# A change to a kernel

A Trainium2 kernel in raw Bass. Each change is traced through the code before it is run; then its result is given, and at the end why.

## The inputs

From the reference program:

~~~python
kernel_name = 'mk_early_fusion_d2_tok_img256_r4_d71518'
~~~

The reference program's inputs, by name, type and shape:

~~~text
x: float32 [16, 3, 128, 128]
txt: float32 [16, 128, 64]
L0_tok_W: float32 [64, 768]
L0_tok_b: float32 [64]
L0_attn_Wq: float32 [512, 64]
L0_attn_Wk: float32 [64, 64]
L0_attn_Wv: float32 [64, 64]
L0_attn_Wo: float32 [64, 512]
L0_ffn_Wg: float32 [64, 8]
L0_ffn_bg: float32 [8]
L0_ffn_W1: float32 [8, 64, 128]
L0_ffn_b1: float32 [8, 128]
L0_ffn_W2: float32 [8, 128, 64]
L0_ffn_b2: float32 [8, 64]
L1_attn_slow_W: float32 [1296, 64]
L1_attn_out_W: float32 [64, 256]
L1_attn_ln_g: float32 [64]
L1_attn_ln_b: float32 [64]
L1_ffn_attention_mask: float32 [8, 1, 1, 1024]
L1_ffn_wr: float32 [64, 1]
L1_ffn_br: float32 [1]
L1_ffn_w1: float32 [64, 256]
L1_ffn_b1: float32 [256]
L1_ffn_w2: float32 [256, 64]
L1_ffn_b2: float32 [64]
~~~

## The kernel

This version passes the check below. Parts that the changes do not touch are left out, as marked.

~~~python
import concourse.bass as bass
from concourse import mybir
from contextlib import ExitStack
F32 = mybir.dt.float32
F32R = mybir.dt.float32r
ALU = mybir.AluOpType
ACT = mybir.ActivationFunctionType
AXL = mybir.AxisListType
IMAGES, CHANNELS, SIDE, PATCH = 16, 3, 128, 16
GRID = SIDE // PATCH
D = 64
SEQ = GRID * GRID + 128
P = 128
TILES = IMAGES * SEQ // P
HEADS = 8
PAIRS = HEADS // 2
EXPERTS, HIDDEN = 8, 128
DH = 32
UNITS = 12
BOTH = 2 * UNITS
ROW = BOTH * DH
FFN_HIDDEN = 256
KEPT = SEQ // 2 - 1
EPS = 1e-5
def token_mixer_kernel(nc, x, txt, tok_W, tok_b, Wq, Wk, Wv, Wo, Wg, bg, W1, b1, W2, b2, slow_W, out_W,
                       ln_g, ln_b, wr, br, w1, fb1, w2, fb2, out):
    ctx = ExitStack()
    with ctx:
        ps = ctx.enter_context(nc.psum_tensor("ps", [P, 8, 512], F32))
        class Place:
            def __init__(self):
                self.stack = ExitStack()
            def __call__(self, name, shape, dtype=F32):
                return self.stack.enter_context(nc.sbuf_tensor(name, shape, dtype))
# ... lines 35 to 37 left out
        xn = sb("xn", [P, TILES, 2, D])
        ident = sb("ident", [P, P])
        stat = sb("stat", [P, 2, TILES])
# ... lines 41 to 45 left out
        tokb_sb = sb("tokb_sb", [P, D])
# ... lines 47 to 70 left out
        slowA = early("slowA", [96, HEADS, D])
        slowB = early("slowB", [66, HEADS, D])
        outW_raw = early("outW_raw", [D, 256])
        b1_raw = early("b1_raw", [EXPERTS, HIDDEN])
        fb1_raw = early("fb1_raw", [2, P])
        embed = Place()
        tokW_raw = embed("tokW_raw", [D, CHANNELS * PATCH * PATCH])
        tokWT = embed("tokWT", [CHANNELS * PATCH, PATCH, D])
        pixels = embed("pixels", [CHANNELS * PATCH, IMAGES * GRID * SIDE])
        embed.stack.close()
        attn = Place()
        cen = attn("cen", [P, TILES, D])[:, :, :]
        sq = attn("sq", [P, TILES, D])[:, :, :]
        Qs = [attn(f"Qs{i}", [P, 12, 2, D], F32R) for i in range(2)]
        probs = [attn(f"probs{i}", [P, 12, SEQ]) for i in range(2)]
        WoS = [attn(f"WoS{i}", [P, 12, D]) for i in range(2)]
        negmax = [attn(f"negmax{i}", [P, 12]) for i in range(2)]
        rowsum = [attn(f"rowsum{i}", [P, 12]) for i in range(2)]
        rinv = attn("rinv", [P, 12])
# ... lines 90 to 107 left out
        KK = fast("keys", [P, IMAGES, ROW])[:, :, :]
        UU = fast("values", [P, IMAGES, ROW])[:, :, :]
        prod = fast("prod", [P, 18, ROW])[:, :, :]
        GRAM_ROWS = [prod[:, 3 * i:3 * i + 3, :] for i in range(2)]
        SUM_ROWS = [prod[:, 6 + 2 * i:8 + 2 * i, :] for i in range(3)]
# ... lines 113 to 116 left out
        OLD_ROWS = xn_flat[:, TILES * D:2 * TILES * D].rearrange("p (t r) -> p t r", r=ROW)
# ... lines 118 to 120 left out
        QE1 = [fast(f"QE1_{i}", [P, UNITS, DH]) for i in range(2)]
        QE2 = fast("QE2", [P, UNITS, DH])
# ... lines 123 to 125 left out
        top = fast("top", [P, UNITS])
        rk_top = fast("rk_top", [P, UNITS])
        ksum = fast("ksum", [P, BOTH])
        qsum = fast("qsum", [P, BOTH])
        hs = [fast(f"hs{i}", [P, UNITS, DH]) for i in range(2)]
# ... lines 131 to 148 left out
        def sem(name):
            return ctx.enter_context(nc.semaphore(name))
        ld_attn, ld_slow, ld_tok, ld_image, ld_text, ld_rep, ld_moe, ld_ffn, ld_bias = (
            sem(n) for n in ("ld_attn", "ld_slow", "ld_tok", "ld_image", "ld_text", "ld_rep", "ld_moe", "ld_ffn", "ld_bias"))
# ... lines 153 to 155 left out
        tokw_ready, tokw_evac, embed_ready = sem("tokw_ready"), sem("tokw_evac"), sem("embed_ready")
        wt_ready, wt_evac, wt2_ready, wt2_evac = sem("wt_ready"), sem("wt_evac"), sem("wt2_ready"), sem("wt2_evac")
        vec = sem("vec")
# ... lines 159 to 170 left out
        proj_ready, raw_ready, rk_in, rk_exp, pre_used, hs_ready, soft_in, soft_exp, hsT_ready, hsT_evac, mixo_ready, mixo_used = (
            sem(n) for n in ("proj_ready", "raw_ready", "rk_in", "rk_exp", "pre_used", "hs_ready", "soft_in",
                             "soft_exp", "hsT_ready", "hsT_evac", "mixo_ready", "mixo_used"))
# ... lines 174 to 176 left out
        keys_ready, gram_prod, gram_used, prod_ready, summed, u_sum, u_evac = (
            sem(n) for n in ("keys_ready", "gram_prod", "gram_used", "prod_ready", "summed", "u_sum", "u_evac"))
# ... lines 179 to 182 left out
        def wait(eng, s, value):
            if not (isinstance(value, int) and value <= 0):
                eng.wait_ge(s, value)
        def in_range(s):
            return not isinstance(s, int) or 0 <= s < IMAGES
        def attention_loop(eng, step):
            for s in range(4):
                step(s, s % 2, s // 2)
            with eng.Fori(2, IMAGES // 2 - 1) as q:
                for e in range(2):
                    step(q * 2 + e, e, q)
            for s in range(IMAGES - 2, IMAGES + 2):
                step(s, s % 2, s // 2)
        class Steps:
            def __init__(self, eng, s):
                self.eng, self.s, self.base, self.n = eng, s, 0, 0
            def then(self, ins):
                ins.then_inc(self.s, 1)
                self.n += 1
                self.eng.wait_ge(self.s, self.base + self.n)
            def count(self, ins):
                ins.then_inc(self.s, 1)
                self.n += 1
        SLOW_BANKS = (0, 1, 4)
        EMASK_BANKS = (5, 6, 7, 0, 5, 6)
        SCALE = float(D // HEADS) ** -0.5
        def chunk(n):
            return (2 * (n // 3) - n % 3) % 3
        def columns(n, half):
            hd, r = 2 * (n // 3) + half, (n % 3 + half) % 3
            return (8 * r + hd - chunk(n)) // 3
        FEATURES = 5 * DH + 2
# ... lines 215 to 217 left out
        HALF_ROW = ROW // 2
        U_BANK, HS_BANK, OUT_BANK = 4, 6, 7
        def bs(a, i):
            return a[:, 6 * i:6 * i + 6, :].rearrange("p (b s) f -> p b s f", s=3)
        def old_chunks(t):
            return 1 if t >= 3 else 0
        def olds_before(t):
            return sum(1 for i in range(t) if old_chunks(i))
        def update_chunks(t):
            return sum_chunks(t) - old_chunks(t)
        def sum_chunks(n):
            return (n + 1) // 2
        def gram_chunks(n):
            return (n + 2) // 3
        def sums_before(t, reading):
            n = sum(update_chunks(i) + sum_chunks(i + 1) for i in range(t))
            return n + update_chunks(t) if reading else n
        def coef_chunks(n):
            return (n + 3) // 4
        def coefs_before(t):
            return sum(coef_chunks(i + 1) for i in range(t))
        def grams_before(t):
            return sum(gram_chunks(i) for i in range(1, t))
        def query_parts(to, i):
            source = ps[:, i % 2, 0:2 * SEQ].rearrange("p (h r u) -> p h r u", h=2, r=3)
            return ((to[:, 3 * i:3 * i + 3, 0, :], source[:, 0, :, :]),
                    (to[:, 3 * i:3 * i + 2, 1, :], source[:, 1, 1:3, :]),
                    (to[:, 3 * i + 2, 1, :], source[:, 1, 0, :]))
        def f32(a):
            return a.bitcast(F32)
        block = ctx.enter_context(nc.Block())
        @block.sync
        def _(sp):
# ... lines 251 to 256 left out
            for half in range(2):
# ... lines 258 to 261 left out
                sp.dma_start(fraw[rows_, FW1:FW1 + FFN_HIDDEN], w1).then_inc(ld_moe, 16)
                sp.dma_start(W2_sb[:, :, half, :], W2.rearrange("e k d -> k e d")).then_inc(ld_moe, 16)
            sp.dma_start(w2_sb[:, :, :], w2.rearrange("(a k) d -> k a d", a=2)).then_inc(ld_ffn, 16)
            out_t = out.rearrange("b s d -> (b s) d").rearrange("(t p) d -> p t d", p=P)
# ... lines 266 to 270 left out
        def _(pool):
# ... lines 272 to 279 left out
            for dst, src in ((bg_sb, bg), (tokb_sb, tok_b), (g_sb, ln_g), (b_sb, ln_b), (br_sb, br), (fb2_sb, fb2)):
                pool.dma_start(dst[:, :], src.partition_broadcast(P)).then_inc(ld_bias, 16)
            pool.wait_ge(mix_used, 2 * IMAGES)
            pool.memset(f32(expert_mask[:, :]), 0.0).then_inc(zero_set, 1)
            def by_unit(a, n):
                return a.unsqueeze(1).to_broadcast([P, n, a.shape[1]])
            def values_and_keys(t):
                pool.wait_ge(beta_ready, t + 1)
                ut = UU[:, t, :].rearrange("p (r d) -> p r d", d=DH)
                pool.tensor_tensor(ut, ut, beta[t % 2][:, :, :].rearrange("p u c -> p (u c)").unsqueeze(2)
                                   .to_broadcast([P, BOTH, DH]), ALU.mult).then_inc(values_ready, 1)
                pool.wait_ge(ksum_ready, t + 1)
                kt = KK[:, t, :].rearrange("p (r d) -> p r d", d=DH)
                pool.tensor_tensor(kt, kt, ksum[:, :].unsqueeze(2).to_broadcast([P, BOTH, DH]), ALU.mult).then_inc(keys_ready, 1)
                pool.wait_ge(keys_ready, t + 1)
            def gram_products(t, c):
                m, n = grams_before(t) + c, min(3, t - 3 * c)
                wait(pool, gram_used, m - 1)
                pool.tensor_tensor(GRAM_ROWS[m % 2][:, 0:n, :], KK[:, 3 * c:3 * c + n, :],
                                   by_unit(KK[:, t, :], n), ALU.mult).then_inc(gram_prod, 1)
            def coef_products(t, c):
                m, n = coefs_before(t) + c, min(4, t + 1 - 4 * c)
                pool.wait_ge(query_ready, t + 1)
                wait(pool, coef_used, m - 1)
                for i in range(n):
                    to = COEF1_ROWS[m % 2][:, i, :].rearrange("p (u d) -> p u d", d=DH)
                    ins = pool.tensor_tensor(to, KK[:, 4 * c + i, :].rearrange("p (u c d) -> p c u d", c=2, d=DH)[:, 0, :, :],
                                             QE1[t % 2][:, :, :], ALU.mult)
                ins.then_inc(coef_prod, 1)
            def old_products(t):
                n = 2 * old_chunks(t)
                pool.wait_ge(old_scaled, olds_before(t + 1))
                pool.wait_ge(u_evac, n - 1)
                pool.wait_ge(u_sum, t - 1)
                pool.tensor_tensor(OLD_ROWS[:, 0:n, :].rearrange("p t (r d) -> p t r d", d=DH),
                                   UU[:, 0:n, :].rearrange("p t (r d) -> p t r d", d=DH),
                                   gram_old[:, 0:n, :].unsqueeze(3).to_broadcast([P, n, BOTH, DH]), ALU.mult)\
                    .then_inc(old_prod, 1)
# ... lines 318 to 344 left out
        def _(act):
            for half in range(2):
                act.dma_start(Wq_raw[:, :, half, :], Wq.rearrange("(h k) c -> k h c", k=D)).then_inc(ld_attn, 16)
                act.dma_start(Wv_raw[:, half, :], Wv).then_inc(ld_attn, 16)
            act.dma_start(Wk_raw[:, :], Wk).then_inc(ld_attn, 16)
            act.dma_start(Wo_raw[:, :], Wo).then_inc(ld_attn, 16)
# ... lines 351 to 358 left out
            tv = txt.rearrange("(q two) s d -> two s q d", two=2)
            act.dma_start(hv[D:P, :, 0, :], tv[0, 0:D, :, :]).then_inc(ld_text, 16)
            act.dma_start(hv[0:D, :, 1, :], tv[0, D:P, :, :]).then_inc(ld_text, 16)
            act.dma_start(hv[:, :, 2, :], tv[1, :, :, :]).then_inc(ld_text, 16)
            act.wait_ge(wt_ready, 1)
            for c in range(2):
# ... lines 365 to 374 left out
            def std(k):
                act.wait_ge(var_ready, k + 1)
                act.activation(stat[:, 1, :], stat[:, 1, :], ACT.Sqrt).then_inc(std_ready, 1)
            def split_xT(k, high):
                for c in range(6):
                    act.wait_ge(tr_ready, 6 * k + c + 1)
                    act.activation(high[:, 512 * c:512 * c + 512], ps[:, c, :], ACT.Copy).then_inc(tr_evac_a, 1)
            std(0)
            split_xT(0, xTH)
            def q_halves(b, e):
                wait(act, score_ready, b * 6 - 6)
                for i in range(PAIRS):
                    act.wait_ge(qp_ready, b * 4 + (i + 1))
                    for to, source in query_parts(Qs[e], i):
                        act.activation(to, source, ACT.Copy).then_inc(q_high, 1)
            def exps(b, e):
                wait(act, gt_ready, b - 1)
                wait(act, wos_ready, b - 1)
                for m in range(6):
                    act.wait_ge(max_ready, b * 6 + m + 1)
                    for s in range(2):
                        n = 2 * m + s
                        act.activation(probs[e][:, n, :], ps[:, 2 + m % 3, SEQ * s:SEQ * s + SEQ], ACT.Exp,
                                       bias=negmax[e][:, n:n + 1], accum_out=rowsum[e][:, n:n + 1]).then_inc(exp_done, 1)
            def evacuate_gt(b):
                act.wait_ge(gt_ready, b + 1)
                wait(act, g_ready, b)
                act.activation(GT01[:, :], ps[:, 6, 0:SEQ], ACT.Copy).then_inc(gt_evac, 1)
                act.activation(GT2[:, :], ps[0:D, 6, SEQ:2 * SEQ], ACT.Copy).then_inc(gt_evac, 1)
            def evacuate_g(b, e):
                act.wait_ge(g_ready, b + 1)
                wait(act, mix_ready, b - 1)
                act.activation(Glo[e][:, :, :], ps[:, 5, SEQ:2 * SEQ], ACT.Copy).then_inc(g_evac, 1)
                act.activation(Ghi[e][:, :, :], ps[0:D, 7, SEQ:2 * SEQ], ACT.Copy).then_inc(g_evac, 1)
            def attention_step(s, e, q):
                if in_range(s - 2):
                    evacuate_g(s - 2, e)
                if in_range(s + 1):
                    q_halves(s + 1, 1 - e)
                if in_range(s):
                    exps(s, e)
                if in_range(s - 1):
                    evacuate_gt(s - 1)
# ... lines 418 to 434 left out
            def gelus(ch, before):
                for e in range(EXPERTS):
                    act.wait_ge(up_ready, ch * 8 + (e + 1))
                    act.wait_ge(down_done, ch * 8 + (e + 1))
                    act.activation(hid[e % 4], ps[:, e % 2, :], ACT.Gelu, bias=b1T[:, e:e + 1]).then_inc(gelu_done, 1)
                    if e == 1 and before:
                        summed_rows(ch - 1)
            def summed_rows(ch):
                act.wait_ge(down_done, ch * 8 + 12)
                act.wait_ge(y_ready, ch + 1)
                act.activation(yT[:, :], ps[0:D, 4, :], ACT.Copy).then_inc(yT_evac, 1)
# ... lines 446 to 454 left out
            def pre(t):
                kt = KK[:, t, :].rearrange("p (u c d) -> p u c d", c=2, d=DH)[:, :, 1, :]
                ut = UU[:, t, :].rearrange("p (u f) -> p u f", f=2 * DH)
                for i in range(2):
                    act.wait_ge(proj_ready, 2 * t + i + 1)
                    act.activation(bs(kt, i), units[:, :, :, 64:96], ACT.Copy).then_inc(raw_ready, 1)
                    act.activation(bs(ut, i), units[:, :, :, 96:160], ACT.Copy).then_inc(raw_ready, 1)
                    wait(act, pre_used, t)
                    act.activation(bs(relu_qk[:, :, :], i), units[:, :, :, 0:64], ACT.Relu).then_inc(raw_ready, 1)
                    act.activation(bs(exp_qk[:, :, :], i), units[:, :, :, 0:64], ACT.Exp).then_inc(raw_ready, 1)
                    wait(act, values_ready, t - 1)
                    act.activation(bs(beta[t % 2][:, :, :], i), units[:, :, :, 160:162], ACT.Exp, scale=-1.0).then_inc(raw_ready, 1)
            def rk_softmax(t):
                act.wait_ge(rk_in, t + 1)
                kt = KK[:, t, :].rearrange("p (u c d) -> p u c d", c=2, d=DH)[:, :, 1, :]
                act.activation(kt, kt, ACT.Exp).then_inc(rk_exp, 1)
            def transposed_state(t):
                act.wait_ge(hsT_ready, t + 1)
                wait(act, mixo_ready, t)
                act.activation(hsT[:, :, 0:P], ps[:, OUT_BANK, 0:2 * P].rearrange("p (c n) -> p c n", c=2), ACT.Copy)\
                   .then_inc(hsT_evac, 1)
                act.activation(hsT[:, :, P:SEQ], ps[:, OUT_BANK, 2 * P:3 * P].rearrange("p (c n) -> p c n", c=2), ACT.Copy)\
                   .then_inc(hsT_evac, 1)
            pre(0)
            rk_softmax(0)
            pre(1)
            for t in range(IMAGES):
                if t:
                    act.wait_ge(soft_in, t)
                    act.activation(QE2[:, :, :], QE2[:, :, :], ACT.Exp).then_inc(soft_exp, 1)
                if t + 1 < IMAGES:
                    rk_softmax(t + 1)
                if t:
                    act.wait_ge(u_sum, t)
                    act.activation(UU[:, t, :].rearrange("p (b r) -> p b r", b=2), ps[:, U_BANK:U_BANK + 2, 0:HALF_ROW],
                                   ACT.Copy).then_inc(u_evac, 1)
                    transposed_state(t - 1)
                if t + 2 < IMAGES:
                    pre(t + 2)
# ... lines 494 to 511 left out
        def _(pe):
            def mm(o, lhsT, rhs, start=True, stop=True):
                return pe.matmul(o, lhsT, rhs, start=start, stop=stop)
            def tr(o, in_):
                k = in_.shape[0]
                return pe.transpose(o, in_, ident[0:k, 0:k])
            def mm_split(o, lhsT, high, low):
                mm(o, lhsT, high, stop=False)
                return mm(o, lhsT, low, start=False)
# ... lines 521 to 526 left out
            for q in range(8):
# ... lines 528 to 532 left out
                if q % 4 == 3:
                    last.then_inc(embed_ready, 1)
            pe.wait_ge(ld_attn, 6 * 16)
            for hd in range(HEADS):
# ... lines 537 to 549 left out
            pe.wait_ge(split_low, 3)
            def transpose_x(k, src, rows_):
                pe.wait_ge(norm_ready, k + 1)
                for t in range(TILES):
                    last = tr(ps[0:rows_, t // 4, P * (t % 4):P * (t % 4) + P], src[:, t])
                    if t % 4 == 3:
                        last.then_inc(tr_ready, 1)
            transpose_x(0, xn, P)
            pe.wait_ge(tr_evac_v, 6)
            def queries(b, i):
                high, low = (x_[:, bass.ds(b * SEQ, SEQ)].rearrange("c (u r) -> c r u", r=3) for x_ in (xTH, xTL))
                wait(pe, qp_evac, b * 12 + (3 * i - 3))
                for k in range(2):
                    last = mm_split(ps[:, i % 2, SEQ * k:SEQ * k + SEQ], Nh[:, 2 * i + k, :], high, low)
                last.then_inc(qp_ready, 1)
            def scores(b, e, m):
                high, low = (x_[:, bass.ds(b * SEQ, SEQ)].rearrange("c (o j) -> c j o", j=3) for x_ in (xTH, xTL))
                pe.wait_ge(qp_evac, b * 12 + (3 * ((2 * m + 1) // 3) + 3))
                wait(pe, exp_done, b * 12 + (2 * m - 4))
                for s in range(2):
                    last = mm_split(ps[:, 2 + m % 3, SEQ * s:SEQ * s + SEQ], Qs[e][:, 2 * m + s, :, :], high, low)
                last.then_inc(score_ready, 1)
            def values(b):
                wait(pe, g_evac, b * 2)
                mm_split(ps[:, 5, 0:SEQ], WvT[:, :], xTH[:, bass.ds(b * SEQ, SEQ)], xTL[:, bass.ds(b * SEQ, SEQ)]).then_inc(v_ready, 1)
            def weigh(b, e, m):
                if m == 0:
                    wait(pe, gt_evac, b * 2)
                    pe.wait_ge(wos_ready, b + 1)
                for j, i in (divmod(2 * m, PAIRS), divmod(2 * m + 1, PAIRS)):
                    o = ps[D:P, 6, 0:SEQ] if j == 1 else ps[0:D, 6, SEQ * (j // 2):SEQ * (j // 2) + SEQ]
                    n = 3 * i + (2 * i - j) % 3
                    last = mm(o, WoS[e][:, n, :], probs[e][:, n, :], start=(i == 0), stop=(i == PAIRS - 1))
                if m == 5:
                    last.then_inc(gt_ready, 1)
            def turn(b):
                pe.wait_ge(v_evac, b * 3 + 3)
                wait(pe, mix_used, b * 2)
                pe.wait_ge(gt_evac, b * 2 + 2)
                mm(ps[:, 5, SEQ:SEQ + P], GT01[:, 0:P], ident[:, :])
                mm(ps[:, 5, SEQ + P:2 * SEQ], GT2[:, 0:P], ident[0:D, 0:D])
                mm(ps[0:D, 7, SEQ:SEQ + P], GT01[:, P:SEQ], ident[:, :])
                mm(ps[0:D, 7, SEQ + P:2 * SEQ], GT2[:, P:SEQ], ident[0:D, 0:D]).then_inc(g_ready, 1)
            def mix(b, e):
                pe.wait_ge(g_evac, b * 2 + 2)
                mm(ps[:, 7, 0:SEQ], Vlo[e][:, :, :], Glo[e][:, :, :], stop=False)
                mm(ps[:, 7, 0:SEQ], Vhi[e][:, :, :], Ghi[e][:, :, :], start=False).then_inc(mix_ready, 1)
# ... lines 597 to 641 left out
            def up(ch, e):
                mm_split(ps[:, e % 2, :], W1s[:, e, :], xTH[:, bass.ds(ch * 512, 512)], xTL[:, bass.ds(ch * 512, 512)])\
                    .then_inc(up_ready, 1)
            def spread_mask(ch, e):
                mm(ps[:, 2 + e % 2, :], pick[:, e, :], expert_mask[:, bass.ds(ch * 512, 512)]).then_inc(spread_ready, 1)
            def down(ch, e):
                if e == 0:
                    pe.wait_ge(yT_evac, ch + 1)
                    mm(ps[:, 4, :], b2_rows[:, :, :], f32(expert_mask[:, bass.ds(ch * 512, 512)]), stop=False)
                mm(ps[:, 4, :], W2_sb[:, e, :, :], hid[e % 4], start=False, stop=(e == EXPERTS - 1)).then_inc(down_done, 1)
            def rows(ch):
                pe.wait_ge(yT_evac, ch + 2)
                pe.wait_ge(y_used, ch + 1)
                for i in range(4):
                    last = mm(ps[:, 5, D * i:D * i + D], yT[:, P * i:P * i + P], ident[0:D, 0:D])
                last.then_inc(y_ready, 1)
            def experts(ch, before, more):
                for e in range(EXPERTS):
                    to, ahead = (ch, e + 2) if e + 2 < EXPERTS else (ch + 1, e + 2 - EXPERTS)
                    pe.wait_ge(gelu_done, ch * 8 + (e + 1))
                    if e + 2 < EXPERTS or more:
                        up(to, ahead)
                    pe.wait_ge(masked, ch * 8 + (e + 1))
                    if e + 2 < EXPERTS or more:
                        spread_mask(to, ahead)
                    down(ch, e)
                    if e == 2 and before:
                        rows(ch - 1)
# ... lines 670 to 718 left out
            def sum_reading(t):
                wait(pe, hs_ready, t)
                for c in range(sum_chunks(t + 1)):
                    m = sums_before(t, True) + c
                    pe.wait_ge(prod_ready, m + 1)
                    n = min(2, t + 1 - 2 * c)
                    for i in range(n):
                        row = SUM_ROWS[m % 3][:, i, :].rearrange("p (u c d) -> p c u d", c=2, d=DH)
                        for memory in range(2):
                            last = mm(ps[:, HS_BANK, 0:HALF_ROW], ident[:, :], row[:, memory, :, :],
                                      start=(c == 0 and i == 0 and memory == 0), stop=(2 * c + i == t and memory == 1))
                    last.then_inc(summed, 1)
# ... lines 731 to 765 left out
            def fup(ch, e):
                for a in range(2):
                    mm_split(ps[:, 2 * e + a, :], fsplit[:, FW1 + P * a:FW1 + P * a + P], xTH3[:, bass.ds(ch * 512, 512)],
                             xTL3[:, bass.ds(ch * 512, 512)]).then_inc(fup_ready, 1)
            def fdown(ch, e, c2):
                pe.wait_ge(fgelu_done, ch * 2 + 2)
                pe.wait_ge(fy_free, c2 * 2 + 1)
                for s in range(4):
                    for a in range(2):
                        last = mm(ps[:, 4 + e, D * s:D * s + D], fhid[e][:, a, P * s:P * s + P], w2_sb[:, a, :],
                                  start=(a == 0), stop=(a == 1))
                last.then_inc(fdown_ready, 1)
# ... lines 778 to 784 left out
            fdown(5, 1, 2)
        @block.vector
        def _(dve):
            st = Steps(dve, vec)
            dve.wait_ge(tokw_ready, 1)
            for c in range(2):
                dve.tensor_copy(tokWT[:, 8 * c:8 * c + 8, :], ps[0:CHANNELS * PATCH, c, :]).then_inc(tokw_evac, 1)
            dve.wait_ge(ld_moe, 10 * 16)
            dve.tensor_copy(fraw[:, FWR:FWR + P], wr_raw[:, :].to_broadcast([P, P])).then_inc(wr_set, 1)
            dve.wait_ge(ld_bias, 6 * 16)
            hv = h[:, :, :].rearrange("p (q r) d -> p q r d", r=3)
            for c in range(2):
                dve.wait_ge(embed_ready, c + 1)
                for half in range(2):
                    s = slice(D * half, D * half + D)
                    st.then(dve.tensor_tensor(hv[s, 4 * c:4 * c + 4, half, :], ps[s, 2 + c, 0:256].rearrange("p (q d) -> p q d", d=D),
                                              tokb_sb[s, :].unsqueeze(1).to_broadcast([D, 4, D]), ALU.add))
            dve.wait_ge(ld_text, 3 * 16)
            def spread(a):
                return a.unsqueeze(2).to_broadcast([P, TILES, D])
            def moments(k, src, cen, sq):
                st.then(dve.tensor_reduce(stat[:, 0, :], src, axis=AXL.X, op=ALU.add))
                st.then(dve.tensor_scalar(stat[:, 0, :], stat[:, 0, :], 1.0 / D, None, ALU.mult))
                st.then(dve.tensor_tensor(cen, src, spread(stat[:, 0, :]), ALU.subtract))
                st.then(dve.tensor_tensor(sq, cen, cen, ALU.mult))
                st.then(dve.tensor_reduce(stat[:, 1, :], sq, axis=AXL.X, op=ALU.add))
                dve.tensor_scalar(stat[:, 1, :], stat[:, 1, :], 1.0 / D, EPS, ALU.mult, ALU.add).then_inc(var_ready, 1)
            def normalise(k, dst, cen):
                dve.wait_ge(std_ready, k + 1)
                st.then(dve.reciprocal(stat[:, 0, :], stat[:, 1, :]))
                scale = spread(stat[:, 0, :])
                for i in range(2 if len(dst.shape) == 4 else 1):
                    st.then(dve.tensor_tensor(dst[:, :, i, :] if len(dst.shape) == 4 else dst, cen, scale, ALU.mult))
            def layer_norm(k, src, dst, cen, sq):
                moments(k, src, cen, sq)
                normalise(k, dst, cen)
            def split_xT(k, seen, high, low):
                for c in range(6):
                    dve.wait_ge(tr_evac_a, seen + c + 1)
                    dve.tensor_tensor(low[:, 512 * c:512 * c + 512], ps[:, c, :], f32(high[:, 512 * c:512 * c + 512]),
                                      ALU.subtract).then_inc(tr_evac_v, 1)
            moments(0, h[:, :, :], cen, sq)
            lo = slice(D, P)
            dve.wait_ge(split_high, 2)
            for c in range(2):
                dve.scalar_tensor_tensor(out=Nh[lo, 4 * c:4 * c + 4, :].rearrange("p h c -> p (h c)"), in0=ps[lo, 4 + c, :],
                                         scalar=SCALE, in1=f32(Nh[lo, 4 * c:4 * c + 4, :].rearrange("p h c -> p (h c)")),
                                         op0=ALU.mult, op1=ALU.subtract).then_inc(split_low, 1)
            dve.wait_ge(split_high, 3)
            dve.wait_ge(wt_evac, 3)
            dve.tensor_tensor(WvT[lo, :], ps[lo, 7, 256:384], f32(WvT[lo, :]), ALU.subtract).then_inc(split_low, 1)
            dve.wait_ge(split_high, 5)
            dve.tensor_tensor(W1s[lo, :, :], W1_raw[lo, :, :], f32(W1s[lo, :, :]), ALU.subtract).then_inc(split_low, 1)
            dve.tensor_tensor(fsplit[lo, :], fraw[lo, :], f32(fsplit[lo, :]), ALU.subtract).then_inc(split_low, 1)
            normalise(0, xn[:, :, :, :], cen)
            dve.sem_inc(norm_ready, 1)
            split_xT(0, 0, xTH, xTL)
            def q_halves(b, e):
                for i in range(PAIRS):
                    dve.wait_ge(q_high, b * 12 + (3 * i + 3))
                    for to, source in query_parts(Qs[e], i):
                        dve.tensor_tensor(to[lo], source[lo], f32(to[lo]), ALU.subtract).then_inc(qp_evac, 1)
            def maxima(b, e):
                wait(dve, exp_done, b * 12 - 12)
                for m in range(6):
                    dve.wait_ge(score_ready, b * 6 + m + 1)
                    dve.tensor_reduce(negmax[e][:, 2 * m:2 * m + 2],
                                      ps[:, 2 + m % 3, 0:2 * SEQ].rearrange("p (h s) -> p h s", h=2), axis=AXL.X,
                                      op=ALU.max, negate=True).then_inc(max_ready, 1)
            def evacuate_v(b, e):
                dve.wait_ge(v_ready, b + 1)
                wait(dve, mix_ready, b - 1)
                for dst, p0, c in ((Vlo[e][0:D, :, :], 0, 0), (Vlo[e][D:P, :, :], D, 1), (Vhi[e][:, :, :], 0, 2)):
                    dve.tensor_copy(dst, ps[p0:p0 + D, 5, D * c:D * c + D].unsqueeze(1).to_broadcast([D, 2, D])).then_inc(v_evac, 1)
            def scale_weights(b, e):
                dve.wait_ge(exp_done, b * 12 + 12)
                wait(dve, wos_ready, b)
                dve.reciprocal(rinv[:, :], rowsum[e][:, :]).then_inc(rinv_set, 1)
                dve.wait_ge(rinv_set, b + 1)
                wait(dve, gt_ready, b - 1)
                dve.tensor_tensor(WoS[e][:, :, :], WoT[:, :, :], rinv[:, :].unsqueeze(2).to_broadcast([P, 12, D]), ALU.mult)\
                   .then_inc(wos_ready, 1)
            def residual(b, q, e):
                dve.wait_ge(mix_ready, b + 1)
                own, other = slice(D * e, D * e + D), slice(D - D * e, P - D * e)
                o = ps[:, 7, 0:SEQ].rearrange("p (j d) -> p j d", j=3)
                a = h[own, bass.ds(q * 3 + e, 2), :]
                dve.tensor_tensor(a, a, o[own, 0:3:2, :], ALU.add).then_inc(mix_used, 1)
                a = h[other, bass.ds(q * 3 + 2 * e, 1), :]
                dve.tensor_tensor(a, a, o[other, 1:2, :], ALU.add).then_inc(mix_used, 1)
            def attention_step(s, e, q):
                if in_range(s - 1):
                    scale_weights(s - 1, 1 - e)
                if in_range(s + 1):
                    q_halves(s + 1, 1 - e)
                if in_range(s):
                    maxima(s, e)
                if in_range(s - 2):
                    residual(s - 2, q - 1, e)
                if in_range(s - 1):
                    evacuate_v(s - 1, 1 - e)
# ... lines 886 to 895 left out
            for a in range(EXPERTS):
                if a:
                    dve.tensor_tensor(beats[:, :, a, 0:a], gate[:, :, 0:a],
                                      gate[:, :, a:a + 1].to_broadcast([P, TILES, a]), ALU.is_ge).then_inc(vec, 1)
                    st.n += 1
                if a < EXPERTS - 1:
                    dve.tensor_tensor(beats[:, :, a, a + 1:], gate[:, :, a + 1:],
                                      gate[:, :, a:a + 1].to_broadcast([P, TILES, EXPERTS - 1 - a]), ALU.is_gt).then_inc(vec, 1)
                    st.n += 1
            dve.wait_ge(vec, st.n)
            st.then(dve.tensor_reduce(mask[:, :, :], beats, axis=AXL.X, op=ALU.add))
            dve.tensor_scalar(mask[:, :, :], mask[:, :, :], 2.0, None, ALU.is_lt).then_inc(mask_ready, 1)
            dve.wait_ge(mask_ready, 1)
            dve.sem_inc(y_used, 1)
            def add_rows(ch):
                dve.wait_ge(y_ready, ch + 2)
                a = h[:, bass.ds(ch * 4, 4), :]
                dve.tensor_tensor(a, a, ps[:, 5, 0:4 * D].rearrange("p (i d) -> p i d", d=D), ALU.add).then_inc(y_used, 1)
            def mask_hidden(ch, before):
                for e in range(EXPERTS):
                    dve.wait_ge(spread_ready, ch * 8 + (e + 1))
                    dve.wait_ge(gelu_done, ch * 8 + (e + 1))
                    dve.tensor_tensor(hid[e % 4], hid[e % 4], ps[:, 2 + e % 2, :], ALU.mult).then_inc(masked, 1)
                    if e == 3 and before:
                        add_rows(ch - 1)
# ... lines 921 to 938 left out
            st.then(dve.memset(QE2[:, :, :], 1.0))
            def over_time(a, n):
                return a.unsqueeze(1).to_broadcast([P, n, a.shape[1]])
            def over_width(a):
                return a.unsqueeze(3).to_broadcast([P, a.shape[1], BOTH, DH])
            def keys_in(t):
                dve.wait_ge(raw_ready, 10 * t + 6)
                kt = KK[:, t, :].rearrange("p (u c d) -> p u c d", c=2, d=DH)
                rk, bt = kt[:, :, 1, :], beta[t % 2]
                st.count(dve.tensor_reduce(rk_top[:, :], rk, axis=AXL.X, op=ALU.max))
                dve.wait_ge(raw_ready, 10 * t + 10)
                st.then(dve.tensor_scalar(bt[:, :, :], bt[:, :, :], 1.0, None, ALU.add))
                dve.tensor_tensor(rk, rk, rk_top[:, :].unsqueeze(2).to_broadcast([P, UNITS, DH]), ALU.subtract).then_inc(rk_in, 1)
                dve.reciprocal(bt[:, :, :], bt[:, :, :]).then_inc(beta_ready, 1)
                st.count(dve.scalar_tensor_tensor(out=kt[:, :, 0, :], in0=exp_qk[:, :, DH:2 * DH], scalar=1.0,
                                                  in1=relu_qk[:, :, DH:2 * DH], op0=ALU.min, op1=ALU.add))
            def query(t):
                wait(dve, coef_prod, coefs_before(t - 1))
                dve.scalar_tensor_tensor(out=QE1[t % 2][:, :, :], in0=exp_qk[:, :, 0:DH], scalar=1.0,
                                         in1=relu_qk[:, :, 0:DH], op0=ALU.min, op1=ALU.add).then_inc(query_ready, 1)
            def keys(t):
                dve.wait_ge(rk_exp, t + 1)
                wait(dve, keys_ready, t)
                dve.wait_ge(query_ready, t + 1)
                dve.sem_inc(pre_used, 1)
                dve.wait_ge(vec, st.n)
                kt = KK[:, t, :].rearrange("p (r d) -> p r d", d=DH)
                st.then(dve.tensor_reduce(ksum[:, :], kt, axis=AXL.X, op=ALU.add))
                dve.reciprocal(ksum[:, :], ksum[:, :]).then_inc(ksum_ready, 1)
            def by_width(a):
                return a.rearrange("p t (r d) -> p t r d", d=DH)
            def gram_sums(t, c):
                m, n = grams_before(t) + c, min(3, t - 3 * c)
                dve.wait_ge(gram_prod, m + 1)
                dve.tensor_reduce(gram[:, 3 * c:3 * c + n, :], by_width(GRAM_ROWS[m % 2][:, 0:n, :]), axis=AXL.X, op=ALU.add)\
                   .then_inc(gram_used, 1)
            def scale_gram(t):
                dve.wait_ge(gram_used, grams_before(t + 1))
                n = 2 * old_chunks(t)
                if n:
                    wait(dve, old_prod, olds_before(t))
                    dve.scalar_tensor_tensor(out=gram_old[:, 0:n, :], in0=gram[:, 0:n, :], scalar=-1.0,
                                             in1=over_time(beta[t % 2][:, :, :].rearrange("p u c -> p (u c)"), n),
                                             op0=ALU.mult, op1=ALU.mult).then_inc(old_scaled, 1)
                gt = gram[:, n:t, :]
                st.then(dve.scalar_tensor_tensor(out=gt, in0=gt, scalar=-1.0,
# ... lines 985 to 988 left out
            def weigh_values(m, first, n, weights):
                wait(dve, summed, m - 2)
                dve.tensor_tensor(by_width(SUM_ROWS[m % 3][:, 0:n, :]), by_width(UU[:, first:first + n, :]),
                                  over_width(weights[:, first:first + n, :]), ALU.mult).then_inc(prod_ready, 1)
            def coef_sums(t, c):
                m, n = coefs_before(t) + c, min(4, t + 1 - 4 * c)
                dve.wait_ge(keys_ready, t + 1)
                dve.wait_ge(vec, st.n)
                k4 = KK[:, 4 * c:4 * c + n, :].rearrange("p t (u c d) -> p t c u d", c=2, d=DH)
                q4 = QE2[:, :, :].unsqueeze(1).to_broadcast([P, n, UNITS, DH])
                st.count(dve.tensor_tensor(COEF2_ROWS[:, 0:n, :].rearrange("p t (u d) -> p t u d", d=DH), k4[:, :, 1, :, :], q4, ALU.mult))
                c4 = coef[:, 4 * c:4 * c + n, :].rearrange("p t (u c) -> p t c u", c=2)
                dve.wait_ge(coef_prod, m + 1)
                dve.tensor_reduce(c4[:, :, 0, :], by_width(COEF1_ROWS[m % 2][:, 0:n, :]), axis=AXL.X, op=ALU.add)\
                   .then_inc(coef_used, 1)
                dve.wait_ge(vec, st.n)
                st.count(dve.tensor_reduce(c4[:, :, 1, :], by_width(COEF2_ROWS[:, 0:n, :]), axis=AXL.X, op=ALU.add))
            def soft(t):
                dve.wait_ge(hs_ready, t + 1)
                st.then(dve.tensor_reduce(top[:, :], hs[t % 2][:, :, :], axis=AXL.X, op=ALU.max))
                dve.tensor_tensor(QE2[:, :, :], hs[t % 2][:, :, :], top[:, :].unsqueeze(2).to_broadcast([P, UNITS, DH]),
                                  ALU.subtract).then_inc(soft_in, 1)
            def add_out(t):
                dve.wait_ge(mixo_ready, t + 1)
                q, e = t // 2, t % 2
                if e == 0:
                    parts = ((slice(0, P), 3 * q, 0), (slice(0, D), 3 * q + 1, D))
                else:
                    parts = ((slice(D, P), 3 * q + 1, 0), (slice(0, P), 3 * q + 2, D))
                for s, tile, c in parts:
                    dve.tensor_tensor(h[s, tile, :], h[s, tile, :], ps[s, OUT_BANK, 3 * P + c:3 * P + c + D], ALU.add)\
                       .then_inc(mixo_used, 1)
# ... lines 1021 to 1023 left out
            def update_chunk(t, c):
                if c < update_chunks(t):
                    first = 2 * (c + old_chunks(t))
                    weigh_values(sums_before(t, False) + c, first, min(2, t - first), gram)
            for t in range(IMAGES):
                more = t + 1 < IMAGES
                update_chunk(t, 0)
                update_chunk(t, 1)
                if t:
                    soft(t - 1)
                if more:
                    keys_in(t + 1)
                    query(t + 1)
                update_chunk(t, 2)
                if t:
                    dve.wait_ge(soft_exp, t)
                for memory, query_ in enumerate((QE1[t % 2], QE2)):
                    st.count(dve.tensor_reduce(qsum[:, memory:BOTH:2], query_[:, :, :], axis=AXL.X, op=ALU.add))
                queries_summed = st.n
                if more:
                    keys(t + 1)
                dve.wait_ge(vec, queries_summed)
                st.count(dve.reciprocal(qsum[:, :], qsum[:, :]))
                for c in range((t + 4) // 4):
                    coef_sums(t, c)
                    update_chunk(t, 2 * c + 3)
                    update_chunk(t, 2 * c + 4)
                dve.wait_ge(vec, st.n)
                dve.wait_ge(coef_used, coefs_before(t + 1))
                ct = coef[:, 0:t + 1, :]
                st.then(dve.tensor_tensor(ct, ct, over_time(qsum[:, :], t + 1), ALU.mult))
# ... lines 1055 to 1073 left out
            for c in range(6):
                dve.wait_ge(wcol_ready, c + 1)
                dve.tensor_scalar(wcols[:, 512 * c:512 * c + 512], ps[:, c, :], br_sb[:, 0:1], None, ALU.add).then_inc(rank_vec, 1)
            dve.wait_ge(rank_vec, 6)
            dve.wait_ge(masks_set, 5)
# ... lines 1079 to 1081 left out
            with dve.Fori(0, IMAGES // 2) as q:
                parts = ((slice(0, P), 0, 0, 0), (slice(0, D), 1, 0, 1), (slice(D, P), 1, 1, 1), (slice(0, P), 2, 1, 2))
                for i, (s, r, e, k) in enumerate(parts):
                    cols = wcols[s, bass.ds(q * 384 + SEQ * e, SEQ)]
                    own = wtok[s, bass.ds(q * 3 + r, 1)]
                    dve.scalar_tensor_tensor(out=tie[s, i, :], in0=cols, scalar=own, in1=earlier[s, k, :],
                                             op0=ALU.is_equal, op1=ALU.mult).then_inc(rank_vec, 1)
                dve.wait_ge(rank_vec, q * 8 + 10)
                for i, (s, r, e, k) in enumerate(parts):
# ... lines 1091 to 1099 left out
            for c in range(3):
                t8 = slice(8 * c, 8 * c + 8)
                st.then(dve.tensor_tensor(fy[:, t8, :], fy[:, t8, :], wkeep[:, t8].unsqueeze(2).to_broadcast([P, 8, D]), ALU.mult))
                dve.tensor_tensor(h[:, t8, :], h[:, t8, :], fy[:, t8, :], ALU.add).then_inc(out_ready, 1)
_INS = ['x', 'txt', 'L0_tok_W', 'L0_tok_b', 'L0_attn_Wq', 'L0_attn_Wk', 'L0_attn_Wv', 'L0_attn_Wo', 'L0_ffn_Wg',
        'L0_ffn_bg', 'L0_ffn_W1', 'L0_ffn_b1', 'L0_ffn_W2', 'L0_ffn_b2', 'L1_attn_slow_W', 'L1_attn_out_W',
        'L1_attn_ln_g', 'L1_attn_ln_b', 'L1_ffn_wr', 'L1_ffn_br', 'L1_ffn_w1', 'L1_ffn_b1', 'L1_ffn_w2', 'L1_ffn_b2']
def kernel(**inputs):
# ... lines 1108 to 1113 left out
    for name in _INS:
        a = _np.ascontiguousarray(inputs[name])
        arrays[f"in_{name}_dram"] = a
        args.append(nc.dram_tensor(f"in_{name}_dram", a.shape, _mybir.dt.from_np(a.dtype), kind="ExternalInput").ap())
    result = nc.dram_tensor("out_0_dram", (IMAGES, SEQ, D), F32, kind="ExternalOutput").ap()
# ... lines 1119 to 1122 left out
~~~

## The check

Each version is built for the chip and then run in the instruction-level simulator with its race detector on. The run must end, and the outputs must be finite and agree with the reference within bounds. A version can fail by a data race, a semaphore race, a deadlock, NaN or inf, wrong values, a read of memory that it has not written, or a refusal by the build. The simulator fills memory that was never written with NaN and refuses most reads of bytes that still belong to an earlier tile.

## Change 1, to the kernel above

~~~diff
--- before.py
+++ after.py
@@ -77,6 +77,8 @@
         tokW_raw = embed("tokW_raw", [D, CHANNELS * PATCH * PATCH])
         tokWT = embed("tokWT", [CHANNELS * PATCH, PATCH, D])
         pixels = embed("pixels", [CHANNELS * PATCH, IMAGES * GRID * SIDE])
+        cen0 = embed("cen0", [P, TILES, D])
+        sq0 = embed("sq0", [P, TILES, D])
         embed.stack.close()
         attn = Place()
         cen = attn("cen", [P, TILES, D])[:, :, :]
@@ -466,8 +468,10 @@
                     act.activation(bs(beta[t % 2][:, :, :], i), units[:, :, :, 160:162], ACT.Exp, scale=-1.0).then_inc(raw_ready, 1)
             def rk_softmax(t):
                 act.wait_ge(rk_in, t + 1)
-                kt = KK[:, t, :].rearrange("p (u c d) -> p u c d", c=2, d=DH)[:, :, 1, :]
-                act.activation(kt, kt, ACT.Exp).then_inc(rk_exp, 1)
+                wait(act, keys_ready, t)
+                for u in range(UNITS):
+                    k2 = KK[:, t, (2 * u + 1) * DH:(2 * u + 2) * DH]
+                    act.activation(k2, k2, ACT.Exp, bias=rk_top[:, u:u + 1], accum_out=ksum[:, 2 * u + 1:2 * u + 2]).then_inc(rk_exp, 1)
             def transposed_state(t):
                 act.wait_ge(hsT_ready, t + 1)
                 wait(act, mixo_ready, t)
@@ -481,7 +485,9 @@
             for t in range(IMAGES):
                 if t:
                     act.wait_ge(soft_in, t)
-                    act.activation(QE2[:, :, :], QE2[:, :, :], ACT.Exp).then_inc(soft_exp, 1)
+                    for u in range(UNITS):
+                        act.activation(QE2[:, u, :], hs[(t - 1) % 2][:, u, :], ACT.Exp, bias=top[:, u:u + 1],
+                                       accum_out=qsum[:, 2 * u + 1:2 * u + 2]).then_inc(soft_exp, 1)
                 if t + 1 < IMAGES:
                     rk_softmax(t + 1)
                 if t:
@@ -791,23 +797,16 @@
                 dve.tensor_copy(tokWT[:, 8 * c:8 * c + 8, :], ps[0:CHANNELS * PATCH, c, :]).then_inc(tokw_evac, 1)
             dve.wait_ge(ld_moe, 10 * 16)
             dve.tensor_copy(fraw[:, FWR:FWR + P], wr_raw[:, :].to_broadcast([P, P])).then_inc(wr_set, 1)
-            dve.wait_ge(ld_bias, 6 * 16)
-            hv = h[:, :, :].rearrange("p (q r) d -> p q r d", r=3)
-            for c in range(2):
-                dve.wait_ge(embed_ready, c + 1)
-                for half in range(2):
-                    s = slice(D * half, D * half + D)
-                    st.then(dve.tensor_tensor(hv[s, 4 * c:4 * c + 4, half, :], ps[s, 2 + c, 0:256].rearrange("p (q d) -> p q d", d=D),
-                                              tokb_sb[s, :].unsqueeze(1).to_broadcast([D, 4, D]), ALU.add))
-            dve.wait_ge(ld_text, 3 * 16)
             def spread(a):
                 return a.unsqueeze(2).to_broadcast([P, TILES, D])
-            def moments(k, src, cen, sq):
-                st.then(dve.tensor_reduce(stat[:, 0, :], src, axis=AXL.X, op=ALU.add))
-                st.then(dve.tensor_scalar(stat[:, 0, :], stat[:, 0, :], 1.0 / D, None, ALU.mult))
-                st.then(dve.tensor_tensor(cen, src, spread(stat[:, 0, :]), ALU.subtract))
-                st.then(dve.tensor_tensor(sq, cen, cen, ALU.mult))
-                st.then(dve.tensor_reduce(stat[:, 1, :], sq, axis=AXL.X, op=ALU.add))
+            def squares(src, cen, sq, t):
+                n = t.stop - t.start
+                st.then(dve.tensor_reduce(stat[:, 0, t], src[:, t, :], axis=AXL.X, op=ALU.add))
+                st.then(dve.tensor_scalar(stat[:, 0, t], stat[:, 0, t], 1.0 / D, None, ALU.mult))
+                st.then(dve.tensor_tensor(cen[:, t, :], src[:, t, :], stat[:, 0, t].unsqueeze(2).to_broadcast([P, n, D]), ALU.subtract))
+                st.then(dve.tensor_tensor(sq[:, t, :], cen[:, t, :], cen[:, t, :], ALU.mult))
+                st.then(dve.tensor_reduce(stat[:, 1, t], sq[:, t, :], axis=AXL.X, op=ALU.add))
+            def variances():
                 dve.tensor_scalar(stat[:, 1, :], stat[:, 1, :], 1.0 / D, EPS, ALU.mult, ALU.add).then_inc(var_ready, 1)
             def normalise(k, dst, cen):
                 dve.wait_ge(std_ready, k + 1)
@@ -816,14 +815,25 @@
                 for i in range(2 if len(dst.shape) == 4 else 1):
                     st.then(dve.tensor_tensor(dst[:, :, i, :] if len(dst.shape) == 4 else dst, cen, scale, ALU.mult))
             def layer_norm(k, src, dst, cen, sq):
-                moments(k, src, cen, sq)
+                squares(src, cen, sq, slice(0, TILES))
+                variances()
                 normalise(k, dst, cen)
             def split_xT(k, seen, high, low):
                 for c in range(6):
                     dve.wait_ge(tr_evac_a, seen + c + 1)
                     dve.tensor_tensor(low[:, 512 * c:512 * c + 512], ps[:, c, :], f32(high[:, 512 * c:512 * c + 512]),
                                       ALU.subtract).then_inc(tr_evac_v, 1)
-            moments(0, h[:, :, :], cen, sq)
+            dve.wait_ge(ld_bias, 6 * 16)
+            dve.wait_ge(ld_text, 3 * 16)
+            hv = h[:, :, :].rearrange("p (q r) d -> p q r d", r=3)
+            for c in range(2):
+                dve.wait_ge(embed_ready, c + 1)
+                for half in range(2):
+                    s = slice(D * half, D * half + D)
+                    st.then(dve.tensor_tensor(hv[s, 4 * c:4 * c + 4, half, :], ps[s, 2 + c, 0:256].rearrange("p (q d) -> p q d", d=D),
+                                              tokb_sb[s, :].unsqueeze(1).to_broadcast([D, 4, D]), ALU.add))
+                squares(h, cen0, sq0, slice(12 * c, 12 * c + 12))
+            variances()
             lo = slice(D, P)
             dve.wait_ge(split_high, 2)
             for c in range(2):
@@ -836,7 +846,7 @@
             dve.wait_ge(split_high, 5)
             dve.tensor_tensor(W1s[lo, :, :], W1_raw[lo, :, :], f32(W1s[lo, :, :]), ALU.subtract).then_inc(split_low, 1)
             dve.tensor_tensor(fsplit[lo, :], fraw[lo, :], f32(fsplit[lo, :]), ALU.subtract).then_inc(split_low, 1)
-            normalise(0, xn[:, :, :, :], cen)
+            normalise(0, xn[:, :, :, :], cen0[:, :, :])
             dve.sem_inc(norm_ready, 1)
             split_xT(0, 0, xTH, xTL)
             def q_halves(b, e):
@@ -945,10 +955,9 @@
                 dve.wait_ge(raw_ready, 10 * t + 6)
                 kt = KK[:, t, :].rearrange("p (u c d) -> p u c d", c=2, d=DH)
                 rk, bt = kt[:, :, 1, :], beta[t % 2]
-                st.count(dve.tensor_reduce(rk_top[:, :], rk, axis=AXL.X, op=ALU.max))
+                dve.tensor_reduce(rk_top[:, :], rk, axis=AXL.X, op=ALU.max, negate=True).then_inc(rk_in, 1)
                 dve.wait_ge(raw_ready, 10 * t + 10)
                 st.then(dve.tensor_scalar(bt[:, :, :], bt[:, :, :], 1.0, None, ALU.add))
-                dve.tensor_tensor(rk, rk, rk_top[:, :].unsqueeze(2).to_broadcast([P, UNITS, DH]), ALU.subtract).then_inc(rk_in, 1)
                 dve.reciprocal(bt[:, :, :], bt[:, :, :]).then_inc(beta_ready, 1)
                 st.count(dve.scalar_tensor_tensor(out=kt[:, :, 0, :], in0=exp_qk[:, :, DH:2 * DH], scalar=1.0,
                                                   in1=relu_qk[:, :, DH:2 * DH], op0=ALU.min, op1=ALU.add))
@@ -957,13 +966,13 @@
                 dve.scalar_tensor_tensor(out=QE1[t % 2][:, :, :], in0=exp_qk[:, :, 0:DH], scalar=1.0,
                                          in1=relu_qk[:, :, 0:DH], op0=ALU.min, op1=ALU.add).then_inc(query_ready, 1)
             def keys(t):
-                dve.wait_ge(rk_exp, t + 1)
                 wait(dve, keys_ready, t)
                 dve.wait_ge(query_ready, t + 1)
                 dve.sem_inc(pre_used, 1)
                 dve.wait_ge(vec, st.n)
-                kt = KK[:, t, :].rearrange("p (r d) -> p r d", d=DH)
-                st.then(dve.tensor_reduce(ksum[:, :], kt, axis=AXL.X, op=ALU.add))
+                k1 = KK[:, t, :].rearrange("p (u c d) -> p u c d", c=2, d=DH)[:, :, 0, :]
+                st.then(dve.tensor_reduce(ksum[:, 0:BOTH:2], k1, axis=AXL.X, op=ALU.add))
+                dve.wait_ge(rk_exp, UNITS * (t + 1))
                 dve.reciprocal(ksum[:, :], ksum[:, :]).then_inc(ksum_ready, 1)
             def by_width(a):
                 return a.rearrange("p t (r d) -> p t r d", d=DH)
@@ -1005,9 +1014,7 @@
                 st.count(dve.tensor_reduce(c4[:, :, 1, :], by_width(COEF2_ROWS[:, 0:n, :]), axis=AXL.X, op=ALU.add))
             def soft(t):
                 dve.wait_ge(hs_ready, t + 1)
-                st.then(dve.tensor_reduce(top[:, :], hs[t % 2][:, :, :], axis=AXL.X, op=ALU.max))
-                dve.tensor_tensor(QE2[:, :, :], hs[t % 2][:, :, :], top[:, :].unsqueeze(2).to_broadcast([P, UNITS, DH]),
-                                  ALU.subtract).then_inc(soft_in, 1)
+                dve.tensor_reduce(top[:, :], hs[t % 2][:, :, :], axis=AXL.X, op=ALU.max, negate=True).then_inc(soft_in, 1)
             def add_out(t):
                 dve.wait_ge(mixo_ready, t + 1)
                 q, e = t // 2, t % 2
@@ -1035,13 +1042,14 @@
                     keys_in(t + 1)
                     query(t + 1)
                 update_chunk(t, 2)
-                if t:
-                    dve.wait_ge(soft_exp, t)
-                for memory, query_ in enumerate((QE1[t % 2], QE2)):
-                    st.count(dve.tensor_reduce(qsum[:, memory:BOTH:2], query_[:, :, :], axis=AXL.X, op=ALU.add))
+                st.count(dve.tensor_reduce(qsum[:, 0:BOTH:2], QE1[t % 2][:, :, :], axis=AXL.X, op=ALU.add))
+                if t == 0:
+                    st.count(dve.tensor_reduce(qsum[:, 1:BOTH:2], QE2[:, :, :], axis=AXL.X, op=ALU.add))
                 queries_summed = st.n
                 if more:
                     keys(t + 1)
+                if t:
+                    dve.wait_ge(soft_exp, UNITS * t)
                 dve.wait_ge(vec, queries_summed)
                 st.count(dve.reciprocal(qsum[:, :], qsum[:, :]))
                 for c in range((t + 4) // 4):
~~~

### Trace

1. The diff, hunk by hunk:
 - `cen0` and `sq0`, `[P, TILES, D]`, are added at the end of `embed`, after `pixels`.
 - `rk_softmax` becomes twelve in-place Exps on `KK` with bias `rk_top` and `accum_out` into odd `ksum` columns. `rk_exp` rises by 12 per t, behind a new `keys_ready` wait.
 - The QE2 Exp becomes twelve Exps from `hs`, with bias `top` and `accum_out` into odd `qsum` columns. `soft_exp` rises by 12.
 - `moments` splits into `squares` over a tile slice and `variances`. The embed loop moves below, with the `ld_text` wait ahead of it.
 - `normalise(0)` reads `cen0`.
 - `keys_in` writes a negated max, which carries `rk_in`; the subtract goes.
 - `keys` reduces even columns only and waits on `rk_exp` later.
 - `soft` keeps only a negated max.
 - The main loop reduces QE1 into even `qsum`, reduces QE2 only at t=0, and waits on `soft_exp` after `keys(t+1)`.

2. Bytes of the new embed tensors. Per partition `tokW_raw` is 3072, `tokWT` 4096 and `pixels` 16·8·128·4 = 65536, so `cen0` starts at 72704 from the embed base and `sq0` ends at 84992. Does chunk 0's arithmetic overwrite live pixels? All five tensors are allocated before `embed.stack.close()`, so they are disjoint. The fast set has 49152 + 49152 + 55296 = 153600 in three tensors alone, so growth of 12288 in embed is unlikely to set the peak.

3. Can an attention tensor overwrite `cen0` before `normalise(0)`? Printed attn tensors take 6144·2 + 6144·2 + 9216·2 + 3072·2 + about 432 bytes, near 49400. They end below 72704. The attn lines after `rinv` are left out. Shapes visible in use (Vlo, Vhi, Glo, Ghi, GT01, GT2, and possibly Nh, WoT, WvT) add roughly 15000, still below 72704. The printed part closes this; the unseen part stays a small risk.

4. Tile slices. Pairs `4c:4c+4` with three tiles each are tiles 12c..12c+11, exactly `slice(12 * c, 12 * c + 12)`. Half 0 writes `h[0:64, 3q]` and half 1 `h[64:128, 3q+1]`. The other halves and tile 3q+2 come from the three text DMAs, and `ld_text` 48 is waited before either slice. Each op in `squares` goes through `st.then`, so stat columns 0..11 and 12..23 are complete before `variances`. The reductions give `[P, 12]` from `[P, 12, 64]`; the broadcast is `[P, 12, D]`. Later `layer_norm` uses slice 0..24, the old computation. PE still writes bank 3 while the Vector engine reads bank 2, and the new work between touches SBUF only.

5. Key softmax, t=0. `keys_in(0)` needs `raw_ready` 6: increments 1 and 6 are the two `kt` halves, so all raw keys are in. The reduce stores -max and raises `rk_in` to 1. ACT then computes exp(k - max) per unit on columns (2u+1)·32..(2u+2)·32, which matches c=1 of "(u c d)". Bias is `[P, 1]` fp32, as the Trainium skill's ScalarE page permits. ACT reading its own writes is ordered through `raw_ready`, the Vector wait and `rk_in`.

6. Is in-place writing ordered with the max read? `rk_in` is on the reading instruction's completion. The Vector op still writing `kt[:, :, 0, :]` touches the other 32 columns of each pair, so no byte is shared.

7. `ksum` ownership. Before writing columns for t, ACT waits `keys_ready` t, so the Pool multiply of t-1 has read `ksum`, and that followed the reciprocal through `ksum_ready`. At t=0 nothing earlier reads it under this name. The Vector reduce fills even columns after its own `keys_ready` wait. Then `rk_exp` 12(t+1), which is 12, 96 at t=7, 192 at t=15, covers all twelve odd columns before the reciprocal. Even columns are covered by `st.then`. All 24 are written.

8. `rk_top` reuse: `keys_in(t+1)` overwrites it after `keys(t)` has waited for `rk_exp` 12(t+1). The call for t=0 lies in lines left out, but its counts follow the same function.

9. Does the new ACT wait make a cycle? In iteration t, `rk_softmax(t+1)` needs `rk_in` t+2 from `keys_in(t+1)` and `keys_ready` t+1 from Pool's keys of t. The latter needs `ksum_ready` t+1, produced by the Vector `keys(t)` one iteration before, and `beta_ready` t+1, also earlier. For t=0 those come from the prologue, with ACT's `rk_softmax(0)` ahead of `pre(1)`. `pre(1)` needs `pre_used` 1, which `keys(0)` raises before its `rk_exp` wait. Pool's printed waits need older values, such as `u_evac` 1 and `u_sum` t-1; its calling order is left out. The old Vector code already stopped at `keys_ready` t+1 inside `keys(t+1)`. No cycle shows.

10. `pre_used` is now raised without `rk_exp`. Can `pre(t+2)` write `relu_qk` or `exp_qk` too soon? Both readers are Vector ops, the last being `query`, whose `query_ready` is waited first. The key feature op is earlier in the same queue; the skill calls that queue strict FIFO. `rk_exp` never covered that op, because `rk_in` preceded it. `beta` is still guarded by `values_ready` and by the same in-order point.

11. Query softmax, t=1. `soft(0)` waits `hs_ready` 1, stores -max of `hs[0]`, and raises `soft_in` to 1. ACT writes QE2 and odd `qsum`. The last prior readers are `coef_sums(0)` for QE2 and the `ct` multiply for `qsum`; the Vector engine waits `vec` on both before the next iteration, hence before `soft_in`. Those edges close the two overwrites.

12. `hs` and `top` lifetime. ACT reads `hs[(t-1)%2]` in iteration t; the Vector wait for 12t sits before the coefficients of t. The buffer's next content is state t+1, an iteration later, and its reduction is a consumer of t+1. `top` is rewritten by `soft(t)` after that wait. The writer of `hs` is left out, but `hs_ready` orders the printed reader.

13. Totals at t=0: ACT does nothing, so the t==0 reduce of the ones in QE2 gives 32 in each odd column; QE1 gives the even ones. At t=7 the wait is 84, at t=15 it is 180, matching ACT's 12 per iteration from t=1. The reciprocal also waits `queries_summed`. `keys(t+1)` touches no `qsum` or QE2. `coef_sums` reads QE2 after the `soft_exp` wait, so the moved wait still covers it.

14. Does ACT on odd `qsum` clash with the Vector even reduce at the same time? Strides of two fp32 words keep them apart. `accum_out` starts each sum from its own instruction, as `rowsum` relies on in `exps` with no clearing.

15. Weighing: no value, order or count failed. The riskiest new access is ACT writing `ksum` odd columns, closed by `wait(act, keys_ready, t)` and `dve.wait_ge(rk_exp, UNITS * (t + 1))`. Remaining doubt is `cen0` against unseen attn tensors and unseen Pool order. The forecast is a pass.

Verdict before the run: it passes the check (chance of passing: 85 in 100).

### Result

The version passed the check.

## Why change 1 passed

A near version failed with a data race:

~~~text
RaceCondition: Single-core race (core 0)
WRITE(sq) without proper synchronization with prior op READ(tokWT) which is PE instruction #93, but this WRITE is only synchronized with PE instructions through #80.
Prior Instruction I-2164 :  PE Matmult out=[dt.float32@ps_set+1536:[[4096, 128], [1, 64]]] in=[dt.float32@tokWT_set+768:[[1024, 48], [1, 64]], dt.float32@pixels_set+8204:[[16384, 48], [16, 128]]] start_tensor_calc=False stop_tensor_calc=False tile_size=(64, 128) tile_position=(0, 0) 
[cut]
~~~

From that version to this one:

~~~diff
--- before.py
+++ after.py
@@ -78,4 +78,6 @@
         tokWT = embed("tokWT", [CHANNELS * PATCH, PATCH, D])
         pixels = embed("pixels", [CHANNELS * PATCH, IMAGES * GRID * SIDE])
+        cen0 = embed("cen0", [P, TILES, D])
+        sq0 = embed("sq0", [P, TILES, D])
         embed.stack.close()
         attn = Place()
@@ -831,5 +833,5 @@
                     st.then(dve.tensor_tensor(hv[s, 4 * c:4 * c + 4, half, :], ps[s, 2 + c, 0:256].rearrange("p (q d) -> p q d", d=D),
                                               tokb_sb[s, :].unsqueeze(1).to_broadcast([D, 4, D]), ALU.add))
-                squares(h, cen, sq, slice(12 * c, 12 * c + 12))
+                squares(h, cen0, sq0, slice(12 * c, 12 * c + 12))
             variances()
             lo = slice(D, P)
@@ -845,5 +847,5 @@
             dve.tensor_tensor(W1s[lo, :, :], W1_raw[lo, :, :], f32(W1s[lo, :, :]), ALU.subtract).then_inc(split_low, 1)
             dve.tensor_tensor(fsplit[lo, :], fraw[lo, :], f32(fsplit[lo, :]), ALU.subtract).then_inc(split_low, 1)
-            normalise(0, xn[:, :, :, :], cen)
+            normalise(0, xn[:, :, :, :], cen0[:, :, :])
             dve.sem_inc(norm_ready, 1)
             split_xT(0, 0, xTH, xTL)
~~~

The riskiest spot is the early arithmetic. `squares` for c = 0 now runs after only `dve.wait_ge(embed_ready, 1)`, while PE may still be computing the second half of the embedding. The old kernel called `moments` after both `embed_ready` waits, so its writes to `cen` and `sq` came after PE's last embed read.

`attn` is opened after `embed.stack.close()`, so it reuses those bytes. From the shared base, `cen` covers 0 to 6144 and `sq` 6144 to 12288. `tokWT` covers 3072 to 7168, and `pixels` starts at 7168.

The near version passed `cen, sq`. Its message names `WRITE(sq)` against `READ(tokWT)` by PE #93, with synchronization only through #80. The read is at element 768 of `tokWT`, byte 3072 + 3072 = 6144, exactly where `sq` begins. Its output `ps_set+1536` is bank 3, the c = 1 half.

The lines that differ allocate `cen0` and `sq0` inside `embed` before the close. They occupy 72704 to 84992, clear of `tokWT` and `pixels`, and `normalise` reads `cen0`. The deciding rule comes from code and message together: a compute instruction may rewrite a closed stack's bytes that another engine reads only after that engine's last readers of those same bytes are waited for or drained.

On a chip. No chip run of this version is shown, and a pass in the simulator leaves that open.

The trace in hindsight. The forecast was right. Step 2 decided it: it asked whether chunk 0's arithmetic overwrites live embed data and closed this by the allocation before `embed.stack.close()`. It named only "live pixels"; the run shows `tokWT` was at stake, which its disjointness also covers.

Step 3 is false in "about 432 bytes": two `negmax`, two `rowsum` and `rinv` are 5 · 48 = 240. Its total "near 49400" holds, since 49152 + 240 = 49392.

Step 3 also rested on a guess of "roughly 15000" for unprinted attn tensors, and steps 8, 9 and 12 touched left-out lines. The pass settles the doubts about `cen0` and Pool's order for the simulator.

To carry over. When work is moved ahead of a wait to overlap another engine, check whether its scratch shares bytes with a closed allocation scope whose buffers that engine still reads, and recount the byte ranges.
